# A change to a kernel

A Trainium2 kernel in raw Bass. Each change is traced through the code before it is run; then its result is given, and at the end why.

## The inputs

From the reference program:

~~~python
kernel_name = 'mk_flamingo_gated_d2_seqx_r8_6d8ba3'
~~~

The reference program's inputs, by name, type and shape:

~~~text
x: float32 [16, 128, 128]
ctx_1024: float32 [16, 77, 128]
g_xattn: float32 [2]
g_ffn: float32 [2]
L0_xattn_Wq: float32 [128, 128]
L0_xattn_bq: float32 [128]
L0_xattn_Wk: float32 [128, 128]
L0_xattn_bk: float32 [128]
L0_xattn_Wv: float32 [128, 128]
L0_xattn_bv: float32 [128]
L0_xattn_Wo: float32 [128, 128]
L0_xattn_bo: float32 [128]
L0_ffn_norm1_w: float32 [128]
L0_ffn_norm2_w: float32 [128]
L0_ffn_wq: float32 [128, 128]
L0_ffn_wk: float32 [128, 128]
L0_ffn_wv: float32 [128, 128]
L0_ffn_wo: float32 [128, 128]
L0_ffn_router_w: float32 [128, 8]
L0_ffn_sh_gate: float32 [128, 256]
L0_ffn_sh_up: float32 [128, 256]
L0_ffn_sh_down: float32 [256, 128]
L0_ffn_e_gate: float32 [8, 128, 256]
L0_ffn_e_up: float32 [8, 128, 256]
L0_ffn_e_down: float32 [8, 256, 128]
L1_xattn_w_sim: float32 [384]
L1_xattn_b_sim: float32 [1]
L1_xattn_W_qv: float32 [512, 128]
L1_xattn_b_qv: float32 [128]
L1_ffn_Wg: float32 [16, 128]
L1_ffn_We_gate: float32 [16, 64, 128]
L1_ffn_We_up: float32 [16, 64, 128]
L1_ffn_We_down: float32 [16, 128, 64]
L1_ffn_Ws_gate: float32 [256, 128]
L1_ffn_Ws_up: float32 [256, 128]
L1_ffn_Ws_down: float32 [128, 256]
L1_ffn_Wsg: float32 [1, 128]
~~~

## The kernel

This version passes the check below. Parts that the changes do not touch are left out, as marked.

~~~python
from contextlib import ExitStack
import concourse.bass as bass
from concourse import mybir
F32 = mybir.dt.float32
BF16 = mybir.dt.bfloat16
F32R = mybir.dt.float32r
I32 = mybir.dt.int32
U32 = mybir.dt.uint32
ALU = mybir.AluOpType
ACT = mybir.ActivationFunctionType
AX = mybir.AxisListType
P = 128
B = 16
D = 128
# ... lines 15 to 19 left out
G = 4
GB = B // G
GT = GB * P
# ... lines 23 to 35 left out
LAG = 3
HALVE = 2
SELECT_AT = (3, 6, 9)
def build(nc, a, out):
# ... lines 40 to 45 left out
    NCH, NSC, NBC = (NC0 + 2, NC1 + 2), (NC0, NC1 + 2), (E0, NC1 + 1)
    OFF = [(0, 0, 0), (G * NCH[0], G * NSC[0], G * NBC[0])]
    with ExitStack() as ctx:
# ... lines 49 to 52 left out
        PS = ctx.enter_context(nc.psum_tensor("PS", [P, 8, 512], F32))
        X = sb("X", [P, B, D])
# ... lines 55 to 60 left out
        identf = sb("identf", [P, P])
# ... lines 62 to 64 left out
        tg = sb("tg", [P, 4])
# ... lines 66 to 148 left out
        SG, HH = work[2:4], work[4:6]
        HHI = [sb(f"HHI{u}", [P, GT], F32R) for u in range(LAG)]
        HLO = [sb(f"HLO{u}", [P, GT], F32R) for u in range(LAG)]
        YT = sb("YT", [P, GT])
# ... lines 153 to 178 left out
        out_done = sem("out_done")
        a_sem = {n: sem(f"a_{n}") for n in ("t", "kv", "kq", "v2", "s", "pt", "y", "y_half", "xt", "kq_sb", "v2_sb", "e", "pt_sb",
                                            "ln", "kv_sb", "mx", "d", "sum", "den", "p", "x", "st", "mv", "xn", "bq", "bias")}
        b_sem = {n: sem(f"b_{n}") for n in ("t", "qkv", "k_t", "q_t", "s", "qm_t", "st", "den", "wo", "xt", "hq", "hk", "q_sb", "qm_sb", "exp",
                                            "t32", "v", "k_sb", "max", "m", "rden", "ct", "z", "zs", "xn", "split_k", "split_q")}
        r_sem = [stage(f"r{m}", pe="t lg ct", act="h ht ct_sb", dve="e1 e2 cs" + " lg_sb top root" * (m == 0),
# ... lines 185 to 187 left out
        m_sem = stage("m", pe="bc g u down yn", act="silu hi yt", dve="scaled hid x st", pool="lo yx")
        c_sem = stage("c", pe="t s bt at bbt hq hc o", act="xn e3 xt exp bexp at_sb hq_sb",
                      dve="mx a bb bc hcr xh wb xu x mv", pool="cg xb sc")
# ... lines 191 to 193 left out
        def turn_of(m, g, c):
            assert NCH[0] % LAG == 0
            return (c if m == 0 else g * NCH[1] + c) % LAG
# ... lines 197 to 200 left out
        def mixtures(eng, chunks, first_steps, second_steps, matching):
            n0, n1 = NCH
            def pick(*parts):
                return {c: [f for steps, lo, hi in parts if lo + c < hi for f in steps.get(lo + c, ())] for c in range(n0)}
# ... lines 205 to 208 left out
            before, last = matching(G - 2), matching(G - 1)
            chunks(1, 0, pick((before, n0, n0 + n1), (last, 0, n1)))
            chunks(1, 1, pick((before, n0 + n1, 2 * n0), (last, n1, 2 * n1)))
            chunks(1, 2, pick((last, 2 * n1, 3 * n1)))
# ... lines 213 to 217 left out
        def routed(p):
            return slice(0, GB) if p == 0 else slice(GB, B)
        def is_last(g):
            return isinstance(g, int) and g == G - 1
        def by_chunk(*steps):
            made = {}
            for c, f in steps:
                made.setdefault(c, []).append(f)
            return made
        def heads_of(j):
            return range(8 * (j // 2) + j % 2, 8 * (j // 2) + 8, 2)
        def batches(slot_of, first, last):
            for s in range(first, last):
# ... lines 231 to 236 left out
        def _(sp):
            def tokens(g):
                sp.dma_start(X[:, g * GB:(g + 1) * GB, :], a["x"][g * GB:(g + 1) * GB].rearrange("b s d -> s b d")).then_inc(x_in[g], 16)
            def context(k):
                at = slice(k * B // 2, (k + 1) * B // 2)
                sp.dma_start(ctx_nat[:, at, :], a["ctx_1024"][at].rearrange("b s d -> s b d")).then_inc(ctx_in[k], 16)
# ... lines 243 to 251 left out
            for to, what in smalls:
                sp.dma_start(to, what).then_inc(small_in, 16)
            for i, n in enumerate(("wq", "wk")):
                sp.dma_start(wqkv[:, i * D:(i + 1) * D], a["L0_ffn_" + n]).then_inc(wb_in, 16)
            by_head = a["L0_ffn_wv"].rearrange("k (c i u d) -> k c i u d", c=2, i=HB, u=2)
            for j in range(HB):
                sp.dma_start(wqkv[:, 2 * D + COL * j:2 * D + COL * (j + 1)].rearrange("k (i d) -> k i d", i=HB),
                             by_head[:, j // 2, :, j % 2, :]).then_inc(wb_in, 16)
            for j in range(HB):
                for i, head in enumerate(heads_of(j)):
                    at = COL * i + DH * j
                    sp.dma_start(wo[at:at + DH, :], a["L0_ffn_wo"][DH * head:DH * head + DH, :]).then_inc(wb_in, 16)
            sp.dma_start(wr0[:], a["L0_ffn_router_w"]).then_inc(wr_in, 16)
            for k, n in enumerate(KINDS):
                r = raw[k % 2]
                if k == 2:
                    sp.wait_ge(halved, 1)
                if n == "down":
                    sp.dma_start(r[:, 0:NC0, :], a["L0_ffn_e_down"].rearrange("e (c f) d -> f (e c) d", c=F0 // P)).then_inc(raw_in[k], 16)
                    sp.dma_start(r[:, NC0:NC0 + 2, :], a["L0_ffn_sh_down"].rearrange("(c f) d -> f c d", f=P)).then_inc(raw_in[k], 16)
                else:
                    sp.dma_start(r[:, 0:NC0, :].rearrange("d (e f) c -> d e (f c)", e=E0),
                                 a["L0_ffn_e_" + n].rearrange("e d f -> d e f")).then_inc(raw_in[k], 16)
                    sp.dma_start(r[:, NC0:NC0 + 2, :].rearrange("d a c -> d (a c)"), a["L0_ffn_sh_" + n]).then_inc(raw_in[k], 16)
            sp.dma_start(wr1_nat[0:E1, :], a["L1_ffn_Wg"]).then_inc(wr_in, 16)
            sp.dma_start(wr1_nat[E1:E1 + 1, :], a["L1_ffn_Wsg"]).then_inc(wr_in, 16)
            sp.dma_start(wqv[:], a["L1_xattn_W_qv"].rearrange("(k d) n -> d k n", d=D)).then_inc(wqv_in, 16)
            for k, n in enumerate(KINDS):
                r = raw[(k + 1) % 2]
                if k < 2:
                    sp.wait_ge(halved, k + 2)
                else:
                    sp.wait_ge(turn_ps, 3)
                if n == "down":
                    sp.dma_start(r[:, 0:NC1, :].rearrange("d c (a f) -> d (c a) f", a=2),
                                 a["L1_ffn_We_down"].rearrange("e d f -> d e f")).then_inc(raw_in[3 + k], 16)
                    sp.dma_start(r[:, NC1:NC1 + 2, :].rearrange("d a f -> d (a f)"), a["L1_ffn_Ws_down"]).then_inc(raw_in[3 + k], 16)
# ... lines 289 to 298 stand in the diff
                pool.sem_inc(s, 1)
            n = [0]
            def step(ins):
                n[0] += 1
                ins.then_inc(pool_c, 1)
                pool.wait_ge(pool_c, n[0])
            step(pool.memset(identf[:], 0.0))
            step(pool.affine_select(out=identf[:], in_=identf[:], compare_op=ALU.not_equal, fill=1.0, base=0,
# ... lines 307 to 312 left out
            step(pool.tensor_copy(identb[:], identf[:]))
# ... lines 314 to 323 left out
            def moments(at, n):
                st = stats[:, at, :]
                pool.tensor_tensor(p_a[:, 0:n], st[:, :, 1], st[:, :, 4], ALU.add)
                pool.tensor_tensor(p_b[:, 0:n], st[:, :, 1], st[:, :, 4], ALU.subtract)
# ... lines 328 to 339 left out
            def first_scales(lo, hi):
                at, n = slice(lo * GB, hi * GB), (hi - lo) * GB
                pool.wait_ge(dve_c, hi)
# ... lines 343 to 346 left out
            def scales_of_group(g):
                at = slice(g * GB, (g + 1) * GB)
# ... lines 349 to 362 left out
            def normalised_group(g):
# ... lines 364 to 367 left out
                for j in range(GB):
                    b = g * GB + j
                    ins = pool.tensor_scalar(XGA[g % 2][:, j, :], X[:, b, :], rstd[:, b:b + 1], nmr[:, b:b + 1], ALU.mult, ALU.add)
                ins.then_inc(a_sem["xn"], 1)
            def bias_group(g):
                pool.wait_ge(a_sem["xn"], g + 1)
                Xg = X[:, g * GB:(g + 1) * GB, :]
                pool.tensor_tensor(Xg, Xg, tgbo[:].unsqueeze(1).broadcast_to([P, GB, D]), ALU.add).then_inc(a_sem["bias"], 1)
# ... lines 376 to 386 left out
            step(pool.tensor_scalar(tgbo[:], bo_r[:], tg[:, 0:1], None, ALU.mult))
# ... lines 388 to 415 left out
            def normalised(b):
                k, i = b // HALF, b % HALF
                pool.tensor_scalar(Z[:, b, :], X[:, b, :], rs2[:, k, 0, i:i + 1], nmr[:, b:b + 1], ALU.mult, ALU.add).then_inc(b_sem["xn"], 1)
            def split_keys(b):
# ... lines 420 to 423 left out
                pool.tensor_tensor(S[:, :, 0:8], k, S[:, :, 8:16], ALU.subtract).then_inc(b_sem["split_k"], 1)
            def split_queries(b):
# ... lines 426 to 430 left out
                pool.tensor_tensor(S[:, :, 24:32], q, S[:, :, 32:40], ALU.subtract).then_inc(b_sem["split_q"], 1)
            def halves_of_weights(b):
# ... lines 433 to 436 left out
                for k, c in pieces[max(b - 3, 0) * per_batch:max(b - 2, 0) * per_batch if b < B - 1 else len(pieces)]:
# ... lines 438 to 441 left out
                    ins = pool.tensor_tensor(W0L[k][:, at, :], raw[k % 2][:, at, :], W0H[k][:, at, :].bitcast(F32), ALU.subtract)
# ... lines 443 to 465 left out
            def token_scales(lo, n):
                at = slice(lo, lo + n)
# ... lines 468 to 479 left out
            def low_tokens(m, g):
                pool.wait_ge(r_sem[m]["ht"], g * 2 + 3)
                at = bass.ds(g * GT, GT)
                pool.tensor_tensor(H2L[:, at], HT[m][side(m, g)][:], H2H[:, at].bitcast(F32), ALU.subtract).then_inc(r_sem[m]["low"], 1)
            def ffn_input(b):
                pool.wait_ge(b_sem["zs"], b + 2)
                at = E3T[:, 0:2 * D].rearrange("p (b d) -> p b d", b=2)
                step(pool.tensor_scalar(at, Z[:, b:b + 2, :], tg[:, 2:3], None, ALU.mult))
                step(pool.tensor_tensor(X[:, b:b + 2, :], X[:, b:b + 2, :], at, ALU.add))
                if b % GB == 2:
                    pool.sem_inc(m_sem["yx"], 1)
            token_scales(GB, 2 * GB)
            root_of_token_scales(GB, 2 * GB)
            low_tokens(0, 0)
# ... lines 494 to 497 left out
            def chunks(m, g, inserts):
                n = NCH[m]
                base = g * n + OFF[m][0]
                start = isinstance(g, int) and m == 0 and g == 0
                for c in range(n):
                    if not (start and c == 0):
                        rest(m, g, base, c - 1, start)
                    for f in inserts.get(c, ()):
                        f()
            def rest(m, g, base, k, start=False):
                pool.wait_ge(m_sem["hi"], base + k + 2)
                if not (start and k < LAG):
                    pool.wait_ge(m_sem["down"], base + k - (LAG - 1) + 1)
                t = turn_of(m, g, k)
                pool.tensor_tensor(HLO[t][:], HH[k % 2][:], HHI[t][:].bitcast(F32), ALU.subtract).then_inc(m_sem["lo"], 1)
            def matching(g):
# ... lines 514 to 520 left out
                def root(i=g, lo=0):
                    y, v, h, t, less_mean = parts(lo)
                    pool.wait_ge(c_sem["mv"], i + 2)
                    pool.tensor_tensor(less_mean, gmoments[:, lo:2 * GB, 0], wide(few[:, 2:3], lo), ALU.mult)
                    chained(i, 1, pool.tensor_tensor(v, gmoments[:, lo:2 * GB, 1], wide(few[:, 0:1], lo), ALU.add))
                    pool.tensor_tensor(h, v, wide(less_half[:], lo), ALU.mult)
                    chained(i, 2, pool.tensor_tensor(y, v, wide(less_half[:], lo), ALU.pow))
                def better_root(i=g, lo=0):
                    y, v, h, t, less_mean = parts(lo)
                    chained(i, 3, pool.tensor_tensor(t, y, y, ALU.mult))
                    chained(i, 4, pool.tensor_tensor(t, t, h, ALU.mult))
                    chained(i, 5, pool.tensor_tensor(t, t, wide(few[:, 1:2], lo), ALU.add))
                    chained(i, 6, pool.tensor_tensor(y, y, t, ALU.mult))
                    pool.tensor_tensor(gnmr[:, lo:2 * GB], less_mean, y, ALU.mult).then_inc(c_sem["sc"], 1)
                def context(j):
                    pool.wait_ge(c_sem["hq"], g + 1)
                    pool.tensor_copy(CG[:, j:j + 2, :], ctx_nat[:, bass.ds(g * GB + j, 2), :]).then_inc(c_sem["cg"], 1)
                def bias(j):
# ... lines 539 to 550 stand in the diff
                act.dma_start(w_nat[:, i, :], a["L0_xattn_" + n]).then_inc(wa_in, 16)
            for n, dst in (("bk", bk_c), ("bv", bv_c), ("bq", bq_c)):
                act.dma_start(dst[:], col(a["L0_xattn_" + n])).then_inc(bias_in, 16)
            act.dma_start(gates[:, 0:2], row(a["g_xattn"], P)).then_inc(gates_in, 16)
            act.dma_start(gates[:, 2:4], row(a["g_ffn"], P)).then_inc(gates_in, 16)
            act.dma_start(bo_r[:], row(a["L0_xattn_bo"], P)).then_inc(bo_in, 16)
# ... lines 557 to 559 left out
            act.activation(w_t[:].rearrange("p a b -> p (a b)"), PS[:, 0, 0:3 * D], ACT.Copy).then_inc(pre_sb, 1)
            for k in range(4):
                if k == 2:
                    act.wait_ge(gates_in, 16 * 2)
                    act.activation(tg[:], gates[:], ACT.Tanh).then_inc(tg_ready, 1)
                act.wait_ge(pre_ps, 2 + k)
                act.activation(ctx_t[:, 4 * k:4 * k + 4, :], PS[:, 1 + k, 0:4 * TC].rearrange("p (a b) -> p a b", a=4),
                               ACT.Copy).then_inc(pre_sb, 1)
            def folded_keys(g):
                act.wait_ge(a_sem["kq"], g + 1)
                act.activation(KQ[g], PS[:, 0, 0:GB * NK].rearrange("p (b k) -> p b k", b=GB), ACT.Copy).then_inc(a_sem["kq_sb"], 1)
            def folded_values(g):
                act.wait_ge(a_sem["v2"], g + 1)
                act.activation(V2[g], PS[:, 0, 0:2 * D].rearrange("p (k d) -> p k d", k=2), ACT.Copy).then_inc(a_sem["v2_sb"], 1)
            def turned_group(g):
# ... lines 575 to 577 left out
                act.activation(XGTA[g % 2][:], PS[:, 7, :], ACT.Copy).then_inc(a_sem["xt"], 1)
# ... lines 579 to 581 left out
            def turned_probabilities(g):
# ... lines 583 to 585 left out
                act.activation(PAT[g % 2], PS[:, 3, 0:2 * P], ACT.Copy).then_inc(a_sem["pt_sb"], 1)
# ... lines 587 to 607 left out
            def turned_input(b):
# ... lines 609 to 611 left out
                act.activation(XNT[b % 2][:], PS[:, 4, 3 * D:4 * D], ACT.Copy, scale=n1w[:]).then_inc(b_sem["xt"], 1)
            def turned_queries(b):
# ... lines 614 to 616 left out
                act.activation(QT[b % 2][:].rearrange("p c s -> p (c s)"), PS[:, 5, :].bitcast(BF16), ACT.Copy).then_inc(b_sem["q_sb"], 1)
            def turned_queries_less_maximum(b):
# ... lines 619 to 621 left out
                act.activation(QM[b % 2][:].rearrange("p c s -> p (c s)"), PS[:, 6, :].bitcast(BF16), ACT.Copy).then_inc(b_sem["qm_sb"], 1)
            def high(dst, b, i, signal):
                act.wait_ge(b_sem["t32"], b + 1)
                act.activation(dst.rearrange("p h (c d) -> p h c d", c=3),
                               T32[b % 2][:, i, :].rearrange("p (h d) -> p h d", h=H).unsqueeze(2).broadcast_to([P, H, 3, DH]),
                               ACT.Copy).then_inc(signal, 1)
# ... lines 628 to 635 left out
            def turned_tokens(m, g):
                R = r_sem[m]
                act.wait_ge(R["t"], g + 2)
                if m == 1:
                    act.wait_ge(R["lg"], g + 1)
                    act.wait_ge(R["low"], g + 1)
                elif g >= 2:
                    act.wait_ge(R["lg"], g)
                    act.wait_ge(R["low"], g)
                elif g == 1:
                    act.wait_ge(halved, 2)
                bank = RB[m][g if m == 0 else 0]
                scale = {"scale": n2w[:]} if m == 0 else {}
                act.activation(HT[m][side(m, g)][:], PS[:, bank, :], ACT.Copy, **scale).then_inc(R["ht"], 1)
                act.activation(H2H[:, bass.ds(g * GT, GT)], PS[:, bank, :], ACT.Copy, **scale).then_inc(R["ht"], 1)
            def scaled_tokens(g):
                if g == 0:
                    act.wait_ge(r_sem[0]["root"], 2)
# ... lines 654 to 667 left out
            def turned_weights(k, bank, lo, n):
                act.wait_ge(r_sem[0]["ct"], k + 2)
                act.activation(CWT[:, lo * P:(lo + n) * P], PS[:, bank, 0:n * P // 2].bitcast(BF16), ACT.Copy).then_inc(r_sem[0]["ct_sb"], 1)
            def slot(of):
# ... lines 672 to 689 left out
                if of(3) == B - 1:
                    turned_tokens(0, 0)
# ... lines 692 to 712 left out
            S = m_sem
            def chunks(m, g, inserts):
                n, per = NCH[m], MOE[m]["per"]
                base = g * n + OFF[m][0]
                start = isinstance(g, int) and m == 0 and g == 0
                def leading(k):
                    act.wait_ge(S["hid"], base + k + 2)
                    if not (start and k < LAG):
                        act.wait_ge(S["down"], base + k - (LAG - 1) + 1)
                    act.activation(HHI[turn_of(m, g, k)][:], HH[k % 2][:], ACT.Copy).then_inc(S["hi"], 1)
                for c in range(n):
                    if c == LAG and not start:
                        out_t(m, g)
# ... lines 726 to 732 left out
            def out_t(m, g):
                q = g + m * G
                act.wait_ge(S["down"], g * NCH[m] + OFF[m][0] + 1)
                act.wait_ge(S["yn"], q)
                act.activation(YT[:], PS[:, 6, :], ACT.Copy).then_inc(S["yt"], 1)
            def turn(t):
                def go():
                    act.wait_ge(turn_ps, t + 1)
                    if t == 9:
                        act.activation(wr1[:], PS[:, turn_bank(t), 0:E1 + 1], ACT.Copy).then_inc(turn_hi, 1)
                    else:
                        c0, c1 = TURNS[t % 3]
                        act.activation(W1H[t // 3][:, c0:c1, :], PS[:, turn_bank(t), 0:(c1 - c0) * P].rearrange("p (c f) -> p c f", f=P),
                                       ACT.Copy).then_inc(turn_hi, 1)
                return go
            def matching(g):
                def normalised(dst, k, signal):
                    for j in range(GB):
                        ins = act.activation(dst[:, j, :], X[:, g * GB + j, :], ACT.Identity, bias=gnmr[:, k + j:k + j + 1],
                                             scale=grstd[:, k + j:k + j + 1])
                    ins.then_inc(signal, 1)
                def xn():
                    act.wait_ge(c_sem["hc"], g + 1)
                    act.wait_ge(c_sem["sc"], g + 2)
                    normalised(XG, 0, c_sem["xn"])
                def hn():
                    act.wait_ge(c_sem["sc"], g + 3)
                    normalised(HG1, GB, r_sem[1]["h"])
                def xt():
                    act.wait_ge(c_sem["t"], g + 2)
                    act.wait_ge(c_sem["o"], g + 1)
                    act.activation(XGT[:], PS[:, 7, :], ACT.Copy).then_inc(c_sem["xt"], 1)
                    act.wait_ge(c_sem["s"], g + 1)
                    act.activation(E3T[:], PS[:, 7, :], ACT.Identity, bias=w2s[:], scale=w3s[:]).then_inc(c_sem["e3"], 1)
                def exps():
                    act.wait_ge(c_sem["mx"], g + 2)
                    for j in range(GB):
                        act.activation(AM[:, j, :], PS[:, 7, j * TC:(j + 1) * TC], ACT.Exp, bias=nmx[:, j:j + 1],
                                       accum_out=suma[:, j:j + 1]).then_inc(c_sem["exp"], 1)
                def bexp():
                    act.wait_ge(c_sem["bt"], g * 2 + 3)
                    act.activation(BB[0:GB, :], PS[0:GB, 5, 0:P], ACT.Exp, bias=bm[:], accum_out=bs[:, 0:1]).then_inc(c_sem["bexp"], 1)
                def at_sb():
                    act.wait_ge(c_sem["at"], g + 2)
                    act.activation(AMT, PS[0:TC, 7, :], ACT.Copy).then_inc(c_sem["at_sb"], 1)
                def hq_sb():
                    act.wait_ge(c_sem["hq"], g + 2)
                    act.activation(HQ, PS[:, 7, :], ACT.Copy).then_inc(c_sem["hq_sb"], 1)
                def rtanh():
                    act.wait_ge(r_sem[1]["e1"], g * 2 + 2)
                    act.activation(wsel[:, 0:GB, :], wsel[:, 0:GB, :], ACT.Tanh, scale=0.5).then_inc(r_sem[1]["e1"], 1)
# ... lines 784 to 802 stand in the diff
                def __init__(self, s, per):
                    self.s, self.per, self.k, self.base = s, per, 0, 0
                def begin(self, i):
                    self.base, self.k = i * self.per, 0
                def __call__(self, ins, behind=0):
                    self.k += 1
# ... lines 809 to 826 left out
            def moments(st=stats, chain=lnc, lo=0, n=B):
# ... lines 828 to 831 left out
                chain(dve.tensor_tensor(tb, st[:, :, 1], st[:, :, 4], ALU.subtract))
# ... lines 833 to 841 left out
            def first_stats(lo, hi):
                for g in range(lo, hi):
                    dve.wait_ge(x_in[g], 16)
                    for j in range(GB):
                        ins = dve.bn_stats(stats[:, g * GB + j, :], X[:, g * GB + j, :])
                    ins.then_inc(dve_c, 1)
            def first_scales(lo, hi):
                dve.wait_ge(dve_c, hi)
                moments(lo=lo * GB, n=(hi - lo) * GB)
                scales(lo=lo * GB, n=(hi - lo) * GB)
                dve.sem_inc(a_sem["ln"], 1)
            def masked_keys_values(g):
# ... lines 854 to 861 left out
                for to, off, bias in ((KA4[g % 2], 0, bk_c), (VA4[g % 2], GB * NK, bv_c)):
                    ins = dve.scalar_tensor_tensor(
                        out=to.rearrange("p b (l h) -> p (b l) h", h=H),
                        in0=PS[:, 5 + g % 2, off:off + GB * NK].rearrange("p (a h) -> p a h", h=H),
                        scalar=bias[:], in1=mask, op0=ALU.add, op1=ALU.mult)
                ins.then_inc(a_sem["kv_sb"], 1)
            def less_row_maximum(g):
# ... lines 869 to 872 left out
                dve.tensor_reduce(mxA[g % 2][:], S4.rearrange("p (b l h) -> p b h l", b=GB, h=H), AX.X, ALU.max).then_inc(a_sem["mx"], 1)
                dve.wait_ge(a_sem["mx"], g + 1)
                dve.tensor_tensor(PA[g % 2], S4.rearrange("p (b l h) -> p b l h", b=GB, h=H),
                                  mxA[g % 2][:].unsqueeze(2).broadcast_to([P, GB, L, H]), ALU.subtract).then_inc(a_sem["d"], 1)
            def probabilities(g):
                dve.wait_ge(a_sem["e"], g + 1)
                dve.tensor_reduce(mxA[g % 2][:], PA[g % 2].rearrange("p b l h -> p b h l"), AX.X, ALU.add).then_inc(a_sem["sum"], 1)
# ... lines 880 to 883 left out
            def attended(g):
                dve.wait_ge(a_sem["y"], g + 1)
                dve.wait_ge(a_sem["bias"], g + 1)
                Xg = X[:, g * GB:(g + 1) * GB, :]
                dve.scalar_tensor_tensor(out=Xg, in0=PS[:, 1, :].rearrange("p (b d) -> p b d", b=GB),
                                         scalar=tg[:, 0:1], in1=Xg, op0=ALU.mult, op1=ALU.add).then_inc(a_sem["x"], 1)
                dve.wait_ge(a_sem["x"], g + 1)
                for j in range(GB):
                    ins = dve.bn_stats(stats[:, g * GB + j, :], X[:, g * GB + j, :])
# ... lines 893 to 912 left out
            def row_maximum(b, j):
                dve.wait_ge(b_sem["s"], 4 * b + j + 1)
                by_group = nmax[b % 2][:].rearrange("p (c u) -> p c u", u=2)
                dve.tensor_reduce(by_group[:, 4 * (j // 2):4 * (j // 2) + 4, j % 2], PS[:, j % 2, :].rearrange("p (h t) -> p h t", h=4),
                                  AX.X, ALU.max, negate=True).then_inc(b_sem["max"], 1)
            def maximum_in_pieces(b):
# ... lines 919 to 923 left out
                dve.tensor_tensor(S[:, :, 49], nmax[b % 2][:], S[:, :, 48], ALU.subtract).then_inc(b_sem["m"], 1)
# ... lines 925 to 971 left out
            def better_root():
                ta, tb = t_a[:, 0:GB], t_b[:, 0:GB]
                lnc(dve.scalar_tensor_tensor(out=tb, in0=ROOT, scalar=-0.5, in1=ROOT, op0=ALU.mult, op1=ALU.mult))
                lnc(dve.tensor_tensor(tb, tb, ta, ALU.mult))
                lnc(dve.scalar_tensor_tensor(out=ROOT, in0=tb, scalar=1.5, in1=ROOT, op0=ALU.add, op1=ALU.mult))
# ... lines 977 to 985 left out
            def less_largest(p):
# ... lines 987 to 989 left out
                dve.tensor_tensor(PR[:, at, E0], top[:, at, 1], top[:, at, 0], ALU.subtract).then_inc(R0["e1"], 1)
# ... lines 991 to 1041 left out
            def slot(of):
# ... lines 1043 to 1073 left out
                if of(0) == 8:
                    dve.sem_inc(R0["root"], 1)
# ... lines 1076 to 1123 left out
            def differences_of_two():
                dve.tensor_copy(wsel[:, 0:GB, 0], LG[:, 0:GB, E1])
                dve.tensor_tensor(wsel[:, 0:GB, 1], top[:, 0:GB, 1], top[:, 0:GB, 0], ALU.subtract).then_inc(r_sem[1]["e1"], 1)
# ... lines 1127 to 1146 left out
            S = m_sem
            def chunks(m, g, inserts):
                n, per = NCH[m], MOE[m]["per"]
                base = g * n + OFF[m][0]
                start = isinstance(g, int) and m == 0 and g == 0
                for c in range(n):
                    dve.wait_ge(S["silu"], base + c + 2)
                    if c < NSC[m]:
                        e = min(c // per, (n - 2) // per)
                        dve.wait_ge(S["bc"], g * NBC[m] + OFF[m][2] + e + 2)
                        dve.tensor_tensor(SG[c % 2][:], SG[c % 2][:], PS[:, 4, :], ALU.mult).then_inc(S["scaled"], 1)
                        dve.wait_ge(S["scaled"], g * NSC[m] + OFF[m][1] + c + 2)
# ... lines 1159 to 1161 left out
                    dve.tensor_tensor(HH[c % 2][:], PS[:, 2 + c % 2, :], SG[c % 2][:], ALU.mult).then_inc(S["hid"], 1)
                    if c == LAG + 1 and not start:
                        residual(m, g)
                    for f in inserts.get(c, ()):
                        f()
            def ffn_input(g):
                Xg = X[:, g * GB:(g + 1) * GB, :]
                dve.scalar_tensor_tensor(out=Xg, in0=Z[:, g * GB:(g + 1) * GB, :], scalar=tg[:, 2:3], in1=Xg,
                                         op0=ALU.mult, op1=ALU.add)
            def residual(m, g):
                q = g + m * G
                of_first = m == 0 or (isinstance(g, int) and g == 0)
                dve.wait_ge(S["yn"], q + 1)
                dve.wait_ge(S["yx"], 3)
                at = (g - 1) * GB if not (m == 1 and of_first) else (G - 1) * GB
                Xg = X[:, bass.ds(at, GB), :]
                dve.scalar_tensor_tensor(out=Xg, in0=PS[:, 7, :].rearrange("p (b d) -> p b d", b=GB),
                                         scalar=tg[:, 2:3] if of_first else tg[:, 3:4], in1=Xg,
                                         op0=ALU.mult, op1=ALU.add).then_inc(S["x"], 1)
                if of_first:
                    dve.wait_ge(S["x"], q + 1)
                    take_wait()
                    for j in range(GB):
                        ins = dve.bn_stats(gstats[:, j, :], X[:, at + j, :])
                    ins.then_inc(S["st"], 1)
            def turn(t):
                def go():
                    dve.wait_ge(turn_hi, t + 1)
                    c0, c1 = TURNS[t % 3]
                    dve.tensor_tensor(W1L[t // 3][:, c0:c1, :], PS[:, turn_bank(t), 0:(c1 - c0) * P].rearrange("p (c f) -> p c f", f=P),
                                      W1H[t // 3][:, c0:c1, :].bitcast(F32), ALU.subtract).then_inc(turn_lo, 1)
# ... lines 1193 to 1195 left out
            def matching(g):
                def norm(i=g, lo=0):
                    dve.wait_ge(S["st"], 1 + (min(i + 1, G) if isinstance(i, int) else i + 1))
                    dve.wait_ge(c_sem["x"], i + 1)
                    take_wait()
                    for j in range(lo, 2 * GB):
                        ins = dve.bn_aggr(gmoments[:, j, :], gstats[:, j, :])
                    ins.then_inc(c_sem["mv"], 1)
                def mx():
                    CC.begin(g)
                    dve.wait_ge(c_sem["s"], g + 2)
                    CC(dve.tensor_reduce(nmx[:], PS[:, 7, 0:GB * TC].rearrange("p (b t) -> p b t", b=GB), AX.X, ALU.max,
                                         negate=True))
                    dve.scalar_tensor_tensor(out=bt[:], in0=PS[:, 7, GB * TC:GB * TC + GB], scalar=bsim_c[:], in1=nmx[:],
                                             op0=ALU.add, op1=ALU.subtract).then_inc(c_sem["mx"], 1)
                def bmax():
                    dve.wait_ge(c_sem["bt"], g * 2 + 2)
                    dve.tensor_reduce(bm[:], PS[0:GB, 5, 0:P], AX.X, ALU.max, negate=True).then_inc(c_sem["bt"], 1)
                def soft():
# ... lines 1215 to 1217 left out
                    dve.wait_ge(c_sem["bexp"], g + 2)
# ... lines 1219 to 1221 left out
                def bcol():
                    dve.wait_ge(c_sem["bbt"], g + 2)
                    dve.tensor_copy(BCOL[:], PS[:, 5, P:P + GB]).then_inc(c_sem["bc"], 1)
                def product():
                    dve.wait_ge(c_sem["hq_sb"], g + 2)
                    dve.tensor_tensor(XH[:], PS[:, 7, :], XGT[:], ALU.mult).then_inc(c_sem["xh"], 1)
                def weights():
# ... lines 1229 to 1235 left out
                def update():
                    dve.wait_ge(c_sem["o"], g + 2)
                    dve.wait_ge(c_sem["xb"], g * 2 + 3)
                    Xg = X[:, bass.ds(g * GB, GB), :]
                    dve.scalar_tensor_tensor(out=Xg, in0=PS[:, 5, :].rearrange("p (b d) -> p b d", b=GB), scalar=tg[:, 1:2],
                                             in1=Xg, op0=ALU.mult, op1=ALU.add).then_inc(c_sem["xu"], 1)
                    dve.wait_ge(c_sem["xu"], g + 2)
                    take_wait()
                    for j in range(GB):
                        ins = dve.bn_stats(gstats[:, GB + j, :], X[:, g * GB + j, :])
                    ins.then_inc(c_sem["x"], 1)
                def route_a():
                    dve.wait_ge(r_sem[1]["lg"], g + 2)
# ... lines 1249 to 1260 stand in the diff
            dve.memset(gstats[:], 1.0)
            mixtures(dve, chunks, by_chunk(*turns(0, turn, 9), (2, lambda: logits_of_group(1)), (3, lambda: logits_of_group(2)),
                                           (5, lambda: indices(GB, 10)), (7, lambda: logits_of_group(3)), (7, lambda: less_largest(1)),
# ... lines 1264 to 1270 stand in the diff
                pe.sem_inc(s, 1)
            def keep_going(n, to):
                for _ in range(n):
                    pe.transpose(to, identf[:], identf[:])
            pe.wait_ge(consts, 1)
            keep_going(18, PS[:, 7, 0:P])
            pe.wait_ge(wa_in, 16 * 4)
            for i in range(3):
                ins = pe.transpose(PS[:, 0, i * D:(i + 1) * D], w_nat[:, i, :], identf[:])
            ins.then_inc(pre_ps, 1)
            for k in range(4):
                pe.wait_ge(ctx_in[k // 2], 16)
                for j in range(4):
                    ins = pe.transpose(PS[:, 1 + k, j * TC:(j + 1) * TC], ctx_nat[:, 4 * k + j, :], identf[0:TC, 0:TC])
# ... lines 1285 to 1303 left out
            def turn_group(g):
                pe.wait_ge(a_sem["xn"], g + 1)
                if g >= 1:
                    pe.wait_ge(a_sem["xt"], g)
                for j in range(GB):
                    ins = pe.transpose(PS[:, 7, j * P:(j + 1) * P], XGA[g % 2][:, j, :], identf[:])
                ins.then_inc(a_sem["t"], 1)
            def strided_scores(g):
# ... lines 1312 to 1317 left out
                pe.wait_ge(a_sem["xt"], g + 1)
# ... lines 1319 to 1323 left out
            def turn_probabilities(g):
# ... lines 1325 to 1327 left out
                for k in range(2):
                    ins = pe.transpose(PS[:, 3, k * P:(k + 1) * P], PA[g % 2][:, 2 * k:2 * k + 2, :, :].rearrange("p b l h -> p (b l h)"),
                                       identf[:])
                ins.then_inc(a_sem["pt"], 1)
            def attend(g):
# ... lines 1333 to 1336 left out
                for u in range(2):
                    r = slice(NK * u, NK * (u + 1))
# ... lines 1339 to 1398 left out
            def values(b, j):
                pe.wait_ge(b_sem["exp"], 4 * b + j + 1)
                if j == 0:
                    pe.wait_ge(b_sem["v"], b + 1)
                    pe.wait_ge(a_sem["xt"], G)
# ... lines 1404 to 1436 left out
            def turn_input(b):
                pe.wait_ge(b_sem["xn"], b + 1)
# ... lines 1439 to 1441 left out
                pe.transpose(PS[:, 4, 3 * D:4 * D], Z[:, b, :], identf[:]).then_inc(b_sem["t"], 1)
            def project(b):
                pe.wait_ge(b_sem["xt"], b + 1)
# ... lines 1445 to 1467 left out
            def turn_weights(k, bank, lo, n):
                pe.wait_ge(r_sem[0]["cs"], 2 if k == 0 else 3)
                if k == 2:
                    pe.wait_ge(r_sem[0]["ct_sb"], 3)
                for j in range(n):
                    ins = pe.transpose(PS[:, bank, :].bitcast(BF16)[:, j * P:(j + 1) * P], CS[:, lo + j, :], identb[:])
                ins.then_inc(r_sem[0]["ct"], 1)
            S = m_sem
# ... lines 1476 to 1489 left out
            def slot(of):
# ... lines 1491 to 1496 left out
                if of(0) == B - 1:
                    turn_tokens(0, 1)
                    turn_weights(0, 4, 0, GB)
# ... lines 1500 to 1503 left out
                elif of(1) is not None:
# ... lines 1505 to 1568 left out
            def down(m, g, base, k, q):
                pe.wait_ge(S["lo"], base + k + 2)
                if k == 0:
                    pe.wait_ge(S["yt"], q + 1)
                t = turn_of(m, g, k)
                split_product(6, WH[m][2][:, k, :], WL[m][2][:, k, :], HHI[t][:], HLO[t][:],
                              start=(k == 0), stop=(k == NCH[m] - 1)).then_inc(S["down"], 1)
            def turn_out(q):
                pe.wait_ge(S["yt"], q + 1)
                pe.wait_ge(S["x"], q)
                if not isinstance(q, int):
                    pe.wait_ge(c_sem["xh"], q)
                elif q > 1:
                    pe.wait_ge(c_sem["xh"], {4: 3, 5: 3}.get(q, G) + 1)
                if isinstance(q, int) and q == 5:
                    pe.wait_ge(c_sem["exp"], G * GB + 1)
                for j in range(GB):
                    ins = pe.transpose(PS[:, 7, j * P:(j + 1) * P], YT[:, j * P:(j + 1) * P], identf[:])
                ins.then_inc(S["yn"], 1)
            def chunks(m, g, inserts):
                n, per = NCH[m], MOE[m]["per"]
                base = g * n + OFF[m][0]
                start = isinstance(g, int) and m == 0 and g == 0
                q = g + m * G
                xh, xl = H2H[:, bass.ds(g * GT, GT)], H2L[:, bass.ds(g * GT, GT)]
# ... lines 1594 to 1603 stand in the diff
                        split_product(c % 2, WH[m][0][:, c, :], WL[m][0][:, c, :], xh, xl).then_inc(S["g"], 1)
                        pe.wait_ge(S["hid"], base + c)
                        split_product(2 + c % 2, WH[m][1][:, c, :], WL[m][1][:, c, :], xh, xl).then_inc(S["u"], 1)
                    if start and c == 0:
                        pe.wait_ge(consts, 3)
# ... lines 1609 to 1614 stand in the diff
                        down(m, g, base, c - LAG, q)
                    elif not start:
                        down(before, g - 1, base - NCH[before], NCH[before] + c - LAG, q)
                    if c == LAG + 1 and not start:
                        turn_out(q)
                    for f in inserts.get(c, ()):
                        f()
            def turn(t):
                def go():
                    bank = turn_bank(t)
                    if t == 9:
                        pe.wait_ge(turn_lo, 9)
                        pe.transpose(PS[:, bank, 0:E1 + 1], wr1_nat[:], identf[0:E1 + 1, 0:E1 + 1]).then_inc(turn_ps, 1)
# ... lines 1628 to 1635 left out
                    for c in range(c0, c1):
                        ins = pe.transpose(PS[:, bank, (c - c0) * P:(c - c0 + 1) * P], raw[(t // 3 + 1) % 2][:, c, :], identf[:])
                    ins.then_inc(turn_ps, 1)
                return go
            def matching(g):
                def t():
                    pe.wait_ge(c_sem["xn"], g + 2)
                    for j in range(GB):
                        ins = pe.transpose(PS[:, 7, j * P:(j + 1) * P], XG[:, j, :], identf[:])
                    ins.then_inc(c_sem["t"], 1)
                def sims():
                    pe.wait_ge(c_sem["e3"], g + 2)
                    pe.wait_ge(c_sem["xt"], g + 2)
# ... lines 1649 to 1652 left out
                def bts():
                    pe.wait_ge(c_sem["mx"], g + 2)
                    pe.transpose(PS[0:GB, 5, 0:P], bt[:], identf[:]).then_inc(c_sem["bt"], 1)
                def ats():
                    pe.wait_ge(c_sem["a"], g + 2)
                    if is_last(g):
                        pe.wait_ge(S["x"], G + 2)
                    for j in range(GB):
                        ins = pe.transpose(PS[0:TC, 7, j * P:(j + 1) * P], AM[:, j, :], identf[:])
                    ins.then_inc(c_sem["at"], 1)
                def bbts():
                    pe.wait_ge(c_sem["bb"], g + 2)
                    pe.wait_ge(r_sem[1]["ct_sb"], g + 1)
                    pe.transpose(PS[:, 5, P:2 * P], BB[:], identf[:]).then_inc(c_sem["bbt"], 1)
                def hqs():
                    pe.wait_ge(c_sem["at_sb"], g + 2)
# ... lines 1669 to 1672 left out
                def hcs():
# ... lines 1674 to 1677 left out
                def outs():
# ... lines 1679 to 1684 left out
                        ins = pe.matmul(o, XH[:, j * P:(j + 1) * P], wqv[:, 2, :], start=False, stop=True)
                    ins.then_inc(c_sem["o"], 1)
                def ct():
                    pe.wait_ge(r_sem[1]["cs"], g + 2)
                    if not is_last(g):
                        pe.wait_ge(c_sem["bexp"], g + 3)
# ... lines 1691 to 1709 stand in the diff
        'L0_ffn_e_up', 'L0_ffn_e_down', 'L1_xattn_w_sim', 'L1_xattn_b_sim', 'L1_xattn_W_qv', 'L1_xattn_b_qv', 'L1_ffn_Wg',
        'L1_ffn_We_gate', 'L1_ffn_We_up', 'L1_ffn_We_down', 'L1_ffn_Ws_gate', 'L1_ffn_Ws_up', 'L1_ffn_Ws_down', 'L1_ffn_Wsg']
def kernel(**inputs):
    import numpy as _np
    import concourse.bacc as _bacc
    from concourse import mybir as _mybir
# ... lines 1716 to 1726 left out
~~~

## The check

Each version is built for the chip and then run in the instruction-level simulator with its race detector on. The run must end, and the outputs must be finite and agree with the reference within bounds. A version can fail by a data race, a semaphore race, a deadlock, NaN or inf, wrong values, a read of memory that it has not written, or a refusal by the build. The simulator fills memory that was never written with NaN and refuses most reads of bytes that still belong to an earlier tile.

## Change 1, to the kernel above

~~~diff
--- before.py
+++ after.py
@@ -289,10 +289,14 @@
                 else:
                     sp.dma_start(r[:, 0:NC1, :], a[f"L1_ffn_We_{n}"].rearrange("(c a) f d -> (a f) c d", a=2)).then_inc(raw_in[3 + k], 16)
                     sp.dma_start(r[:, NC1:NC1 + 2, :], a[f"L1_ffn_Ws_{n}"].rearrange("(c f) d -> f c d", f=P)).then_inc(raw_in[3 + k], 16)
-            for g in range(G):
+            for g in range(G - 1):
                 sp.wait_ge(m_sem["x"], G + g + 2)
                 sp.dma_start(out[g * GB:(g + 1) * GB].rearrange("b s d -> s b d"), X[:, g * GB:(g + 1) * GB, :]).then_inc(out_done, 16)
-            sp.wait_ge(out_done, 16 * G)
+            for k in range(2):
+                sp.wait_ge(m_sem["x"], 2 * G + 1 + k)
+                at = slice(B - GB + 2 * k, B - GB + 2 * k + 2)
+                sp.dma_start(out[at].rearrange("b s d -> s b d"), X[:, at, :]).then_inc(out_done, 16)
+            sp.wait_ge(out_done, 16 * (G + 1))
         @block.gpsimd
         def _(pool):
             for s in at_one["pool"]:
@@ -539,12 +543,11 @@
                     pool.wait_ge(c_sem["xn"], g + 2)
                     Xg = X[:, bass.ds(g * GB + j, 2), :]
                     pool.tensor_tensor(Xg, Xg, tgb[:].unsqueeze(1).broadcast_to([P, 2, D]), ALU.add).then_inc(c_sem["xb"], 1)
-                of_end = ((21, lambda: root(G, GB)), (21, lambda: better_root(G, GB))) if is_last(g) else ()
+                of_end = ((20, lambda: root(G, GB)), (20, lambda: better_root(G, GB))) if is_last(g) else ()
                 return by_chunk((2, lambda: context(0)), (4, lambda: context(2)), (5, root), (6, better_root), (8, lambda: bias(0)),
-                                (10, lambda: bias(2)), *of_end, (24 if is_last(g) else 27, lambda: low_tokens(1, g)))
+                                (10, lambda: bias(2)), *of_end, (23 if is_last(g) else 27, lambda: low_tokens(1, g)))
             mixtures(pool, chunks, by_chunk((1, lambda: root_of_token_scales(3 * GB, GB)), (3, lambda: low_tokens(0, 1)), (6, lambda: low_tokens(0, 2)),
                                             (8, lambda: low_tokens(0, 3))), {}, matching)
-            rest(1, G, G * NCH[1] + OFF[1][0], -1)
         @block.scalar
         def _(act):
             for i, n in enumerate(("Wk", "Wv", "Wo", "Wq")):
@@ -784,19 +787,23 @@
                 def ct_sb():
                     act.wait_ge(r_sem[1]["ct"], g + 2)
                     act.activation(CWT[:, bass.ds(g * GT, GT)], PS[:, 5, 0:GT // 2].bitcast(BF16), ACT.Copy).then_inc(r_sem[1]["ct_sb"], 1)
-                r = (23, 24, 26, 28) if is_last(g) else (26, 27, 30, 34)
-                return by_chunk((8, xn), (9, xt), (13, exps), (13, bexp), (16, at_sb), (17, hq_sb), (r[0], hn), (r[1], lambda: turned_tokens(1, g)),
+                r = (22, 23, 25, 28) if is_last(g) else (26, 27, 30, 34)
+                s = (12, 15, 16) if is_last(g) else (13, 16, 17)
+                return by_chunk((8, xn), (9, xt), (s[0], exps), (s[0], bexp), (s[1], at_sb), (s[2], hq_sb), (r[0], hn), (r[1], lambda: turned_tokens(1, g)),
                                 (r[2], rtanh), (r[3], ct_sb))
             mixtures(act, chunks, by_chunk(*turns(0, turn), (0, lambda: turned_tokens(0, 1)),
                                            (0, lambda: turned_weights(0, 4, 0, GB)), (1, lambda: turned_tokens(0, 2)), (3, lambda: scaled_tokens(3)),
                                            (5, lambda: turned_tokens(0, 3)), (8, lambda: tangents(1)), (11, lambda: tangent_of_two(1)),
-                                           (15, lambda: turned_weights(1, 5, GB, 2 * GB)), (16, lambda: turned_weights(2, 5, 3 * GB, GB))),
+                                           (16, lambda: turned_weights(1, 5, GB, 2 * GB)), (17, lambda: turned_weights(2, 5, 3 * GB, GB))),
                      by_chunk(*turns(1, turn)), matching)
             every = G * NCH[1] + OFF[1][0]
             act.wait_ge(S["hid"], every + 1)
             act.wait_ge(S["down"], every - LAG + 1)
             act.activation(HHI[(every - 1) % LAG][:], HH[1][:], ACT.Copy).then_inc(S["hi"], 1)
-            out_t(1, G)
+            act.wait_ge(S["down"], every + 1)
+            act.wait_ge(S["yn"], 2 * G)
+            for k in range(2):
+                act.activation(YT[:, k * 2 * P:(k + 1) * 2 * P], PS[:, 6, k * 2 * P:(k + 1) * 2 * P], ACT.Copy).then_inc(S["yt"], 1)
         @block.vector
         def _(dve):
             class Chain:
@@ -1249,12 +1256,12 @@
                     CR.begin(g)
                     logits_of(1, CR, GB)
                     differences_of_two()
-                s = (18, 20) if is_last(g) else (19, 21)
-                steps = [(5, norm), (11, mx), (12, bmax), (14, soft), (17, bcol), (18, product),
-                         (s[0], weights), (s[1], update)]
+                s = (10, 11, 13, 16, 17, 17, 19) if is_last(g) else (11, 12, 14, 17, 18, 19, 21)
+                steps = [(5, norm), (s[0], mx), (s[1], bmax), (s[2], soft), (s[3], bcol), (s[4], product),
+                         (s[5], weights), (s[6], update)]
                 if is_last(g):
-                    steps += [(21, lambda: norm(G, GB))]
-                r = (25, 25, 26, 26, 27) if is_last(g) else (28, 29, 30, 31, 32)
+                    steps += [(20, lambda: norm(G, GB))]
+                r = (24, 24, 25, 25, 26) if is_last(g) else (28, 29, 30, 31, 32)
                 steps += [(r[0], route_a), (r[1], lambda: two_largest(1, CR, GB)), (r[2], lambda: places_of_two(1, CR, GB)),
                           (r[3], lambda: (weights_of_two(g, CR), weighted_places(1, CR, GB))), (r[4], lambda: in_pieces(1, g, CR, GB))]
                 return by_chunk(*steps)
@@ -1264,7 +1271,16 @@
                                            (8, lambda: places(1, 10, B)), (9, lambda: difference_of_two(1)), (10, lambda: difference_summed(1)),
                                            (12, lambda: weights_in_place(1)), (13, lambda: weights_in_pieces(1)), (14, lambda: lower_pieces(1))),
                      by_chunk(*turns(1, turn, 9), (7, lambda: ffn_input(2)), (8, lambda: ffn_input(3))), matching)
-            residual(1, G)
+            last = G * NCH[1] + OFF[1][0] - 1
+            dve.wait_ge(S["hi"], last + 2)
+            dve.wait_ge(S["lo"], last + 1)
+            t = last % LAG
+            dve.tensor_tensor(HLO[t][:], HH[1][:], HHI[t][:].bitcast(F32), ALU.subtract).then_inc(S["lo"], 1)
+            for k in range(2):
+                dve.wait_ge(S["yn"], 2 * G + 1 + k)
+                Xg = X[:, B - GB + 2 * k:B - GB + 2 * k + 2, :]
+                dve.scalar_tensor_tensor(out=Xg, in0=PS[:, (7, 5)[k], 0:2 * D].rearrange("p (b d) -> p b d", b=2), scalar=tg[:, 3:4],
+                                         in1=Xg, op0=ALU.mult, op1=ALU.add).then_inc(S["x"], 1)
         @block.tensor
         def _(pe):
             for s in at_one["pe"]:
@@ -1594,10 +1610,8 @@
                 before = 0 if m == 1 and isinstance(g, int) and g == 0 else m
                 if m == 1:
                     pe.wait_ge(r_sem[1]["low"], g + 2)
-                    pe.wait_ge(r_sem[1]["ct_sb"], g + 2)
                 elif isinstance(g, int) and g == 1:
                     pe.wait_ge(r_sem[0]["low"], G + 1)
-                    pe.wait_ge(r_sem[0]["ct_sb"], 4)
                 for c in range(n):
                     if not (start and c < 2):
                         pe.wait_ge(S["silu"], base + c)
@@ -1609,6 +1623,10 @@
                         pe.wait_ge(r_sem[0]["ct_sb"], 2)
                     if first_of_expert(m, c):
                         e = c // per
+                        if c == 0 and m == 1:
+                            pe.wait_ge(r_sem[1]["ct_sb"], g + 2)
+                        elif c == 0 and isinstance(g, int) and g == 1:
+                            pe.wait_ge(r_sem[0]["ct_sb"], 4)
                         pe.wait_ge(S["scaled"], g * NSC[m] + OFF[m][1] + e * per + 1)
                         pe.matmul(PS[:, 4, :], SEL[m][:, e, :], CWT[:, bass.ds(g * GT, GT)], start=True, stop=True).then_inc(S["bc"], 1)
                     if c >= LAG:
@@ -1691,19 +1709,24 @@
                     for j in range(GB):
                         ins = pe.transpose(PS[:, 5, :].bitcast(BF16)[:, j * P:(j + 1) * P], CS[:, j, :], identb[:])
                     ins.then_inc(r_sem[1]["ct"], 1)
-                r = (24, 25, 28) if is_last(g) else (27, 28, 34)
-                s = (18, 20) if is_last(g) else (19, 21)
-                return by_chunk((9, t), (11, sims), (12, bts), (16, ats), (17, bbts), (17, hqs), (s[0], hcs), (s[1], outs),
+                r = (23, 24, 28) if is_last(g) else (27, 28, 34)
+                s = (10, 11, 15, 16, 17, 19) if is_last(g) else (11, 12, 16, 17, 19, 21)
+                return by_chunk((9, t), (s[0], sims), (s[1], bts), (s[2], ats), (s[3], bbts), (s[3], hqs), (s[4], hcs), (s[5], outs),
                                 (r[0], lambda: turn_tokens(1, g)), (r[1], lambda: logits(1, g)), (r[2], ct))
             pe.wait_ge(wqv_in, 16)
             mixtures(pe, chunks, by_chunk((1, lambda: logits(0, 1)), (1, lambda: turn_tokens(0, 2)),
                                           (2, lambda: logits(0, 2)), (4, lambda: turn_tokens(0, 3)), (6, lambda: logits(0, 3)), *turns(0, turn),
-                                          (15, lambda: turn_weights(1, 5, GB, 2 * GB)), (16, lambda: turn_weights(2, 5, 3 * GB, GB))),
+                                          (16, lambda: turn_weights(1, 5, GB, 2 * GB)), (17, lambda: turn_weights(2, 5, 3 * GB, GB))),
                      by_chunk(*turns(1, turn), (8, lambda: pe.wait_ge(turn_hi, 10))), matching)
             last_base = (G - 1) * NCH[1] + OFF[1][0]
             for k in range(NCH[1] - LAG, NCH[1]):
                 down(1, G - 1, last_base, k, 2 * G - 1)
-            turn_out(2 * G)
+            pe.wait_ge(S["x"], 2 * G)
+            for k in range(2):
+                pe.wait_ge(S["yt"], 2 * G + 1 + k)
+                for j in range(2):
+                    ins = pe.transpose(PS[:, (7, 5)[k], j * P:(j + 1) * P], YT[:, (2 * k + j) * P:(2 * k + j + 1) * P], identf[:])
+                ins.then_inc(S["yn"], 1)
 _INS = ['x', 'ctx_1024', 'g_xattn', 'g_ffn', 'L0_xattn_Wq', 'L0_xattn_bq', 'L0_xattn_Wk', 'L0_xattn_bk', 'L0_xattn_Wv',
         'L0_xattn_bv', 'L0_xattn_Wo', 'L0_xattn_bo', 'L0_ffn_norm1_w', 'L0_ffn_norm2_w', 'L0_ffn_wq', 'L0_ffn_wk',
         'L0_ffn_wv', 'L0_ffn_wo', 'L0_ffn_router_w', 'L0_ffn_sh_gate', 'L0_ffn_sh_up', 'L0_ffn_sh_down', 'L0_ffn_e_gate',
~~~

### Trace

1. The diff, in order.
 - SP: three group stores, then two half stores of X[12:14] and X[14:16] on `m_sem["x"]`; final wait 16*(G+1).
 - Pool: last group's `root`/`better_root` 21→20, `low_tokens` 24→23; the trailing `rest(1, G, ..., -1)` is gone.
 - Act: last-group steps one earlier (exps, bexp, at_sb, hq_sb, hn, tokens, rtanh); `turned_weights` 15/16→16/17; the tail copies YT in halves, two `yt` increments.
 - DVE: last-group steps one earlier; the tail does the last HLO and two half residuals from banks 7 and 5.
 - PE: `ct_sb` waits move to c == 0 beside the bc matmul; last-group steps one earlier; `turn_weights` 16/17; two half transposes into banks 7 and 5.

2. Semaphore counts in the tail. `out_t(m, g)` first runs at q=1 and `turn_out(1)` waits yt≥2, so these stages start at 1. After q=7, yt=8, yn=8, x=8. Act waits yn≥8, so the q=7 transposes have read YT, and down≥every+1, the count after the last down. The halves make yt 9 and 10; PE waits 9 and 10. PE makes yn 9 and 10; DVE waits `2 * G + 1 + k` = 9, 10. DVE makes x 9 and 10; SP waits 6, 7, 8, then 9, 10. There are G-1+2 = 5 stores, and the wait is 16*5 = 80. Counts agree.

3. Tail indices. Transposes read YT columns (2k+j)*128: 0, 128, then 256, 384, exactly the half that Act's copy k wrote. DVE updates X[12:14], then X[14:16], with `tg[:, 3:4]`; the old `residual(1, G)` had at=12 and the same scalar. The output slices `B - GB + 2 * k` are the same. A PSUM input of 2*D = 256 fp32 fits one bank.

4. Does the new HLO on DVE order itself? last = every-1. DVE waits hi≥last+2, raised by Act's tail HHI copy, which itself waited hid≥every+1 (last HH written by DVE) and down≥every-2 = last-1. Down count last-1 means chunk last-3 finished, the previous user of this HLO slot. t = last%3; OFF[1][0] = 4*NCH[0], and NCH[0]%3 is asserted 0, so t = (4*NCH[1]-1)%3, matching `turn_of(1, 3, NCH[1]-1)`. `HH[1]` is what `HH[-1 % 2]` gave. The slot is sound.

5. Two engines now raise `lo`: can a wait be met by either? Pool's final `rest` inside chunks(1,3) is chunk last-1, making lo last+1. DVE waits lo≥last+1 before its own operation, so its increment follows all Pool increments. PE's last down waits last+2. No ambiguity remains.

6. Removed waits in the old tail `turn_out(8)`: `c_sem["xh"]`≥5. `turn_out(7)` on PE takes the same wait (get(7, G)+1 = 5). The x≥8 wait is kept, so DVE's q=7 read of bank 7 precedes the new writes. The dropped yx≥3 on DVE was already met by earlier residuals on that queue.

7. Is bank 5 free for the second half? Its later printed users are update's read, then `ct` at 28 with Act's `ct_sb` read. Update feeds c_sem x, then norm, sc, hn and the token transposes. PE waits r_sem[1] `ct_sb`≥5 in chunks(1,3) at c=0, before the tail. DVE reads bank 7 while PE writes bank 5, and Act reads bank 6 only after down ended. The Trainium skill's PSUM page makes a collision a matter of one bank × quadrant, so these overlaps are allowed.

8. Moved `ct_sb` waits. They now sit before `pe.matmul(PS[:, 4, :], ..., CWT...)`, the printed CWT reader. The matmuls passed over use banks 0 and 2. Inserts in that c follow the wait, so bank 5 stays guarded. This needs `first_of_expert(m, 0)`; its body is left out, but bc counts per expert start at e=0.

9. Step lengths. Last-group step 28 requires 3*n1>28, and the non-last step 34 requires 2*n0>34, so n0≥18 and step 17 exists. The exact constants are left out; n1=10 and n0=18 fit. Then in chunks(1,1), before-steps 28.. fall at c=0.. and last-steps 10.. at c=0..9.

10. Run chunks(1,1) by hand. c=0: PE logits(2), then sims; DVE route_a, then mx. c=1: bts waits mx; bmax waits bts. Does bts overwrite bank 5 before logits are read? mx follows route_a on DVE, whose queue is strict FIFO per the Trainium skill's TensorE page, so a PSUM read in route_a precedes it. Which bank logits use is left out.
 c=2: Act rtanh, then exps (mx) and bexp (bmax). c=3: DVE soft. c=4: `turn_out(5)` waits exp≥17, already raised at c=2; residual q=5 makes x=6. c=5: ats waits x≥6. No cycle.

11. c=6: PE before-`ct` waits bexp≥5, done at c=2, and cs from DVE c=4; then bbts waits ct_sb≥4. Act does ct_sb (step 34) first in c=6, because `pick` lists before ahead of last, then hq_sb. That closes the suspected crossing. DVE bcol at c=6 follows bbts. c=7: PE hcs, DVE product then weights; the DVE stall needs only PE reaching the end of c=7, for which older hid counts suffice. c=9: outs and update both at 19; update's xb≥9 comes from Pool at c=0.

12. chunks(1,2): norm(G) waits c_sem x≥5 from update at the preceding chunk and st≥5, raised by q=4. Pool root at 20 waits mv≥6, Act hn at 22 waits sc≥6, tokens at 23, logits 24, route_a 24, rtanh 25 before the weights at 25, in_pieces 26, ct 28. Every producer sits at an equal or earlier c, with order kept.

13. `turn_weights` at 16/17: PE k=2 waits ct_sb≥3, raised by Act at 16; ct_sb=4 follows at Act's 17, before PE's c=0 wait in group 1. Positions and banks of `turns` are left out; later weight transposes only give earlier turns more time, though a turn at those chunks is not visible.

14. Forecast: no fault follows from the printed lines. The riskiest new access is the transpose into bank 5, closed by the `ct_sb`≥5 wait at c == 0; next is DVE's HLO write, closed by hi≥last+2. Residual doubt rests on the unseen turn banks and aliases.

Verdict before the run: it passes the check (chance of passing: 80 in 100).

### Result

The version passed the check.

## Why change 1 passed

A near version failed with a semaphore race:

~~~text
SemaphoreRace: DVE (I-4682) increments semaphore 222:m_lo from 112 to 113 and is not ordered after PE (I-8591)'s wait for it >= 112, which can be met by Pool (I-1217) (incremented it to 112) and also by this update: on hardware the wait may pass after either.
~~~

From that version to this one:

~~~diff
--- before.py
+++ after.py
@@ -1274,4 +1274,5 @@
             last = G * NCH[1] + OFF[1][0] - 1
             dve.wait_ge(S["hi"], last + 2)
+            dve.wait_ge(S["lo"], last + 1)
             t = last % LAG
             dve.tensor_tensor(HLO[t][:], HH[1][:], HHI[t][:].bitcast(F32), ALU.subtract).then_inc(S["lo"], 1)
~~~

The riskiest place is the hand-over of the last low half from Pool to DVE. Pool's trailing `rest(1, G, G * NCH[1] + OFF[1][0], -1)` is removed and DVE now writes that HLO slot, so `m_lo` has two incrementing engines. PE counts it chunk by chunk: `pe.wait_ge(S["lo"], base + k + 2)`.

The message gives 112 and 113. DVE's increment makes last + 2 = 113, so last = 111. Pool's final increment, for chunk 110, makes 112. PE's wait for 112 is likely the `down` of chunk 110, and the last `down` waits for 113.

In the near version DVE held only `dve.wait_ge(S["hi"], last + 2)`. That counts ScalarE's high halves and does not place DVE behind Pool's subtraction for chunk 110. Pool could still stand at 111, DVE's update could make 112, and PE could read chunk 110's HLO before Pool had written it.

`dve.wait_ge(S["lo"], last + 1)` prevents this: DVE increments only after Pool has made 112, so only Pool can meet that wait. The rule, that a later update must not be able to meet a wait meant for an earlier one, comes from the message. The simulator reported the near version; a chip run is not run.

The trace in hindsight. Step 5 decided it: it asked whether either engine's `lo` increment could meet a wait, and closed it with "DVE waits lo≥last+1 before its own operation". That is the line whose absence raises the message.

Recounted with last = 111: Pool ends at 112, DVE makes 113, and the last `down` waits for 113. Step 4's down count is 110, which is chunk 108, the slot's previous user. The message also bears out step 9's guess: 112 chunks over G = 4 give `NCH` values that sum to 28, as 18 and 10 do.

Steps 8, 10 and 13 rested on left-out lines: the body of `first_of_expert`, the logits bank, and the turn banks. The pass settles those doubts for the simulator only.

To carry over. When the last item of a counted stream moves to another engine that raises the same semaphore, check that the new engine's increment is ordered after the old engine's final increment, for example by a wait for its final count, or after the waits that count the old engine's increments, because a wait on a different semaphore may give neither order.
